# A change to a kernel

A Trainium2 kernel in Tile. Each change is traced through the code before it is run; then its result is given, and at the end why.

## The inputs

From the reference program:

~~~python
kernel_name = 'mk_gnn_preln_d1_gnn_r8_719f78'
~~~

The reference program's inputs, by name, type and shape:

~~~text
x: float32 [12500, 128]
src: int32 [212500]
dst: int32 [212500]
edge_attr_128: float32 [212500, 128]
edge_weight1: float32 [212500, 1]
L0_gnn_Wq: float32 [128, 128]
L0_gnn_bq: float32 [128]
L0_gnn_Wk: float32 [128, 128]
L0_gnn_bk: float32 [128]
L0_gnn_Wv: float32 [128, 128]
L0_gnn_bv: float32 [128]
L0_gnn_Wo: float32 [128, 128]
L0_gnn_bo: float32 [128]
L0_gnn_lam: float32 []
~~~

## The kernel

This version passes the check below. Parts that the changes do not touch are left out, as marked.

~~~python
from contextlib import ExitStack
import concourse.bass as bass
import concourse.tile as tile
from concourse import mybir
from concourse._compat import with_exitstack
F32 = mybir.dt.float32
BF = mybir.dt.bfloat16
I32 = mybir.dt.int32
AF = mybir.ActivationFunctionType
ALU = mybir.AluOpType
AX = mybir.AxisListType
PSUM = bass.MemoryType.PSUM
# ... lines 13 to 20 left out
def general_path(ctx: ExitStack, tc: tile.TileContext, x, src, dst, edge_attr,
                              edge_weight, Wq, bq, Wk, bk, Wv, bv, Wo, bo, lam, out):
    nc = tc.nc
    N, F = x.shape
    E = src.shape[0]
    P = 128
    NH = -(-N // P)
    NREST = N - (NH - 1) * P
    NPART, NFIN = 14, 7
    assert F == P and NH % NPART == 0 and NH % NFIN == 0
    J = E // P
    EREST = E - J * P
    B = 4
    assert J % B == 0 and 0 < EREST < P
    C = 16
# ... lines 36 to 38 left out
    R = 32
    LOG, ATT, DST = 24, 24, 25
    consts = ctx.enter_context(tc.tile_pool(name="consts", bufs=1))
# ... lines 42 to 45 left out
    jp = consts.tile([P, P], I32, name="jp")
    nc.gpsimd.iota(jp, pattern=[[1, P]], base=0, channel_multiplier=-1)
    ident = consts.tile([P, P], F32, name="ident")
    nc.vector.tensor_scalar(ident, jp, 0.0, None, op0=ALU.is_equal)
    ident_b = consts.tile([P, P], BF, name="ident_b")
    nc.vector.tensor_copy(ident_b, ident)
    ident_hi = consts.tile([P, P], BF, name="ident_hi")
    nc.vector.tensor_scalar(ident_hi, ident, float(P), None, op0=ALU.mult)
# ... lines 54 to 67 left out
    end = consts.tile([P, NH], F32, name="end")
# ... lines 69 to 83 left out
    nc.sync.dma_start(bqv[:, 1, :], bv[None, :])
    for b in range(B):
        nc.sync.dma_start(bk_row[:, b, :], bk[None, :])
        nc.sync.dma_start(bo_row[:, b, :], bo[None, :])
    with tc.tile_pool(name="wload", bufs=2) as wload, \
            tc.tile_pool(name="wps", bufs=2, space=PSUM) as wps:
        for w, to in ((Wq, wqv[:, 0, :]), (Wv, wqv[:, 1, :]), (Wk, wk), (Wo, wo)):
            w_in = wload.tile([P, F], F32, name="w_in")
            nc.sync.dma_start(w_in, w)
            w_ps = wps.tile([P, F], F32, name="w_ps")
            nc.tensor.transpose(w_ps, w_in, ident)
# ... lines 95 to 99 left out
    src_i = edges.tile([P, J + 1], I32, name="src_i")
    dst_i = edges.tile([P, J + 1], I32, name="dst_i")
# ... lines 102 to 105 left out
    with tc.tile_pool(name="prep", bufs=1) as prep:
        nc.vector.memset(dst_i[:, J:], 0)
        per_edge(dst, dst_i)
        part = prep.tile([P, J + 1], I32, name="part")
# ... lines 110 to 112 left out
        part = prep.tile([P, J + 1], I32, name="part2")
        nc.vector.tensor_single_scalar(part, dst_i, 7, op=ALU.logical_shift_right)
        nc.vector.tensor_copy(hi_b, part)
        per_edge(src, src_i)
        weight = prep.tile([P, J + 1], F32, name="weight")
        nc.vector.memset(weight[:, J:], 1.0)
        per_edge(edge_weight.rearrange("e o -> (e o)"), weight)
        lam_sb = prep.tile([P, 1], F32, name="lam_sb")
        nc.sync.dma_start(lam_sb, lam[None, :].to_broadcast([P, 1]))
        nc.gpsimd.tensor_tensor(att, weight, lam_sb.to_broadcast([P, J + 1]), op=ALU.pow)
        blank = prep.tile([P, C * R], F32, name="blank")
        nc.vector.memset(blank, 0.0)
        nc.sync.dma_start(ordered[4 * Q - SB:, :].rearrange("(p c) r -> p (c r)", p=P), blank)
# ... lines 126 to 135 left out
    with tc.tile_pool(name="node", bufs=2) as node, \
            tc.tile_pool(name="node_ps", bufs=2, space=PSUM) as node_ps, \
            tc.tile_pool(name="hist", bufs=4) as hist, \
            tc.tile_pool(name="hist_ps", bufs=1, space=PSUM) as hist_ps:
        for lo in range(0, NH, NPART):
# ... lines 141 to 149 left out
            for i in range(NPART):
# ... lines 151 to 154 left out
                nc.tensor.transpose(h_ps, h, ident)
# ... lines 156 to 176 left out
        before = hist.tile([P, 1], F32, name="before", bufs=1)
        nc.vector.tensor_copy(before, before_ps)
        nc.vector.tensor_scalar(end, upto, before, None, op0=ALU.add)
        nc.vector.tensor_sub(start, end, degree)
    def to_rows(pool, at, shape, name):
        p = shape[0]
        a = pool.tile([P] + shape[1:], I32, name=name + "_a")
        b = pool.tile([P] + shape[1:], I32, name=name + "_b")
        c = pool.tile([P] + shape[1:], I32, name=name + "_c")
# ... lines 186 to 192 left out
    with tc.tile_pool(name="work", bufs=3) as work, \
            tc.tile_pool(name="tables", bufs=3) as tables, \
            tc.tile_pool(name="edge_ps", bufs=1, space=PSUM) as edge_ps:
        whole = edge_attr[:J * P, :].rearrange("(p j) f -> p j f", p=P)
        table = start
        for j, nb, p in groups:
# ... lines 199 to 213 left out
            for b in range(nb):
# ... lines 215 to 217 left out
                nc.tensor.matmul(same_ps[:p, b, :p], lo_b[:p, j + b:j + b + 1].to_broadcast([p, p]),
                                 ident_b[:p, :p], start=True, stop=False)
                nc.tensor.matmul(same_ps[:p, b, :p], hi_b[:p, j + b:j + b + 1].to_broadcast([p, p]),
# ... lines 221 to 230 left out
                same = work.tile([P, P], F32, name="same", bufs=2)
# ... lines 232 to 240 left out
            place = work.tile([P, B], I32, name="place")
# ... lines 242 to 244 left out
            for b in range(nb):
                nc.tensor.transpose(eT_ps[:, b, :p], ea[:p, b, :], ident[:p, :p])
# ... lines 247 to 253 left out
            nc.vector.tensor_mul(prod[:p, :nb, 0:2, :], qq[:p, :nb, :, :],
                                 k_ps[:p, :nb, None, :].to_broadcast([p, nb, 2, F]))
# ... lines 256 to 261 left out
            nc.scalar.copy(line[:p, :nb, DST:],
                           dst_f[:p, j:j + nb, None].to_broadcast([p, nb, R - DST]))
# ... lines 264 to 271 left out
    NB = W // P
    lists = ordered.rearrange("(g s e c) r -> s e g (c r)", g=4, s=NS, e=P)
    kept = states.rearrange("(g s e c) r -> s e g c r", g=4, s=NS, e=P)
    with tc.tile_pool(name="scan", bufs=2) as scan, \
            tc.tile_pool(name="scan_ps", bufs=2, space=PSUM) as scan_ps, \
            tc.tile_pool(name="back_ps", bufs=2, space=PSUM) as back_ps:
        last_d, last_m, last_den, last_num = None, None, None, None
        for s in range(NS):
            ls = scan.tile([P, 4, C, R], F32, name="ls", bufs=3)
            nc.sync.dma_start(ls.rearrange("p g c r -> p g (c r)"), lists[s])
            for c0 in range(0, C, NB):
                logit = scan.tile([P, NB, 4 * R], F32, name="logit")
                weight = scan.tile([P, NB, 4 * R], F32, name="weight")
                node_id = scan.tile([P, NB, 4 * R], F32, name="node_id")
                for to, lo, n in ((logit, 0, R), (weight, ATT, 1), (node_id, DST, 1)):
                    nc.gpsimd.tensor_copy(
                        to.rearrange("p c (g r) -> p g c r", g=4),
                        ls[:, :, c0:c0 + NB, lo:lo + n].to_broadcast([P, 4, NB, R]))
# ... lines 290 to 292 left out
                for b in range(NB):
                    cols = slice(b * P, (b + 1) * P)
                    nc.tensor.transpose(l_ps[:, cols], logit[:, b, :], ident)
                    nc.tensor.transpose(a_ps[:, cols], weight[:, b, :], ident)
                    nc.tensor.transpose(d_ps[:, cols], node_id[:, b, :], ident)
# ... lines 298 to 330 left out
                for i, t in enumerate((m[:, 1:], den, num)):
                    t_ps = back_ps.tile([P, NB, 4, R], F32, name="t_ps")
                    for b in range(NB):
                        nc.tensor.transpose(t_ps[:, b].rearrange("p g r -> p (g r)"),
                                            t[:, b * P:(b + 1) * P], ident)
                    nc.scalar.copy(ts[:, :, :, i, :].rearrange("p g b r -> p b g r"), t_ps)
                nc.sync.dma_start(kept[s, :, :, c0:c0 + NB, :].rearrange("e g c r -> e g (c r)"),
                                  ts.rearrange("p g b i r -> p g (b i r)"))
    with tc.tile_pool(name="ends", bufs=1) as ends, \
            tc.tile_pool(name="fin", bufs=2) as fin, \
            tc.tile_pool(name="fin_ps", bufs=2, space=PSUM) as fin_ps:
        valid = ends.tile([P, 4, NH], F32, name="valid")
        pen = ends.tile([P, 4, NH], F32, name="pen")
        spot = ends.tile([P, 4, NH], I32, name="spot")
# ... lines 345 to 356 left out
        for lo in range(0, NH, NFIN):
# ... lines 358 to 365 left out
            for g in range(4):
                m_g = st[:, :, g, 0:LOG]
                nc.vector.tensor_add(m_g, m_g,
                                     pen[:, g, part, None].to_broadcast([P, NFIN, LOG]))
# ... lines 370 to 391 left out
            nc.vector.tensor_mul(score, score,
                                 some[:, part, None].to_broadcast([P, NFIN, HEADS]))
            h = fin.tile([P, NFIN, F], F32, name="h")
            nc.vector.tensor_mul(h.rearrange("p n (h d) -> p (n h) d", d=DIM),
                                 v_sb[:, part, :].rearrange("p n (h d) -> p (n h) d", d=DIM),
                                 score.rearrange("p n h -> p (n h)")[:, :, None]
                                 .to_broadcast([P, NFIN * HEADS, DIM]))
            y = fin.tile([P, NFIN, F], F32, name="y")
            for i in range(0, NFIN, B):
                nb = min(B, NFIN - i)
                h_ps = fin_ps.tile([P, B, P], F32, name="h_ps")
                for b in range(nb):
                    nc.tensor.transpose(h_ps[:, b, :], h[:, i + b, :], ident)
# ... lines 405 to 419 left out
@with_exitstack
def ordered_path(ctx: ExitStack, tc: tile.TileContext, flag, x, src, dst, edge_attr, edge_weight,
                 Wq, bq, Wk, bk, Wv, bv, Wo, bo, lam, out):
    nc = tc.nc
    N, F = x.shape
    E = src.shape[0]
    P = 128
    NI = -(-N // P)
    NP = P * NI
    BE, JN = 512, 4
    NB = -(-E // BE)
    S = 5
    T = (NB + S - 1) // S
    G = T - 1
    RB = 4
    RW = NB // RB
    RC = RB * BE
    EL = E - (NB - 1) * BE
    assert S * G + 1 == NB and NB % RB == 0 and EL % JN == 0
    W = 38
    K3 = 3 * W
    H3 = 3 * HEADS
    R = S * H3
    HEAD = 64
    NU, CU = NI // 2, 7
    CH = 2 * CU
    UN = 2 * P
    LAST = N // 2 - (NU - 1) * P
    assert NI % 2 == 0 and NU % CU == 0 and N % 2 == 0 and 96 <= LAST < P
    START, RATE, NEAR = round(G * BE * N / E), BE * N // E, 90
    PACE, CLOSE = BE * N / E, 60
    def parts_of(u):
        return [s for s in range(S)
                if (s == 0 or START * s - NEAR < UN * (u + 1))
                and (s == S - 1 or UN * u <= START * (s + 1) + NEAR)]
    def stored_at(u):
        of = parts_of(u)
        t = -(-(UN * (u + 1) + NEAR - START * of[0]) // RATE)
        return t + 2 if len(of) == 1 and t < T else None
    dram = ctx.enter_context(tc.tile_pool(name="dram", bufs=1, space=DRAM))
    q_table = dram.tile([NP, F], F32, name="q_table")
    q3_table = dram.tile([3 * NP, F], BF, name="q3_table")
    rel_d = dram.tile([NB, BE], BF, name="rel_d")
    base_d = dram.tile([NB], I32, name="base_d")
    far_d = dram.tile([NB * BE + JN], BF, name="far_d")
    sums = [dram.tile([NP, 2, 2 * H3], F32, name=f"sums{i}") for i in range(S)]
    consts = ctx.enter_context(tc.tile_pool(name="consts", bufs=1))
    jp = consts.tile([P, P], I32, name="jp")
    nc.gpsimd.iota(jp, pattern=[[1, P]], base=0, channel_multiplier=-1)
    ident = consts.tile([P, P], F32, name="ident")
    nc.vector.tensor_scalar(ident, jp, 0.0, None, op0=ALU.is_equal)
    third = consts.tile([P, 1], F32, name="third")
    threes = consts.tile([P, W], F32, name="threes")
    nc.gpsimd.iota(threes, pattern=[[3, W]], base=0, channel_multiplier=-1,
                   allow_small_or_imprecise_dtypes=True)
    blocks = consts.tile([RW, RB], F32, name="blocks")
    nc.gpsimd.iota(blocks, pattern=[[1, RB]], base=0, channel_multiplier=RB,
                   allow_small_or_imprecise_dtypes=True)
    nc.vector.tensor_scalar(threes, threes, 0.0, None, op0=ALU.is_le)
    nc.vector.tensor_reduce(third, threes, AX.X, ALU.add)
    before = consts.tile([P, 1], F32, name="before")
    nc.vector.tensor_scalar(before, third, -1.0, None, op0=ALU.mult)
    ones3 = consts.tile([3, P], BF, name="ones3")
    nc.vector.memset(ones3, 1.0)
    eps = consts.tile([P, 1], F32, name="eps")
    nc.vector.memset(eps, EPS)
    wq, wv, wk, wo = [consts.tile([P, F], F32, name=n) for n in ("wq", "wv", "wk", "wo")]
    b3 = consts.tile([3, 3, F], BF, name="b3")
    bv3, bk3, bo3 = [b3[:, i, None, :].to_broadcast([3, JN, F]) for i in range(3)]
    bq_all = consts.tile([P, F], F32, name="bq_all")
    inv = consts.tile([P, NI], F32, name="inv")
    shift = consts.tile([P, NI], F32, name="shift")
    blank = jp.bitcast(F32)[:, :2 * 2 * H3]
    src_i = consts.tile([P, NB, JN], I32, name="src_i")
    att_t = consts.tile([P, NB, JN], F32, name="att_t")
    K4 = 1 + S * JN
    shows = consts.tile([K4, JN, S, W], BF, name="shows")
    ends_t = [consts.tile([K4, P], BF, name=f"ends_t{i}") for i in range(2)]
    for to in ends_t:
        nc.vector.memset(to[0:1, :], 1.0)
# ... lines 500 to 506 stand in the diff
    edges = ctx.enter_context(ExitStack())
    gath = edges.enter_context(tc.tile_pool(name="gath", bufs=QQ))
    load = edges.enter_context(tc.tile_pool(name="load", bufs=2))
    pinned = {}
    def pin(inst):
        engine = str(inst.ins.engine)
        if engine in pinned:
            tc.add_manual_dep(inst.ins, pinned[engine], mybir.DependencyInfo(
                mybir.DependencyClass.NoSync, mybir.DependencyReason.DATA), reason="in order")
        pinned[engine] = inst.ins.name
        return inst
    def rows_in(to, t, q):
        top, cut = (RW - 1) * RC, 96
        pin(q.dma_start(to[0:cut, :], t[:cut * RC].rearrange("(r c) -> r c", c=RC)))
        pin(q.dma_start(to[cut:RW - 1, :], t[cut * RC:top].rearrange("(r c) -> r c", c=RC)))
        pin(q.dma_start(to[RW - 1:RW, :E - top], t[None, top:E]))
    qqs, st, eas, behind, base_v, places = {}, {}, {}, {}, {}, {}
    def block_rows(t):
        lo = t if t < G else t - 1
        return lo, slice(0, S * G) if t < G else slice(1, S * G + 1)
    def fetch(t):
        if t >= T:
            return
        far = load.tile([R, BE + 1], BF, name="far", bufs=4)
        lo = t * BE
        of = bass.AP(far_d.tensor, far_d.offset + lo, [[G * BE, S], [0, H3], [1, BE + 1]])
        pin(nc.sync.dma_start(far, of))
        _, base_v[t] = nc.values_load_multi_w_load_instructions(
            bases[0:1, t:t + (S - 1) * G + 1:G], engines=[mybir.EngineType.SP], min_val=0, max_val=N - 1,
            skip_runtime_bounds_check_because="the indices of nodes are below N")
        st[t] = dict(far=far)
    def fetch_places(t):
        if t >= G:
            return
        at, part = block_rows(t)
        relb = places[t] = load.tile([P, S, BE], BF, name="relb")
        pin(nc.sync.dma_start(relb, rel_d[part].rearrange("(s b) e -> s b e", b=G)
                              [None, :, at, :].to_broadcast([P, S, BE])))
    def fetch_rows(t, of=range(S)):
        if t >= G:
            return
        if 0 in of:
            st[t]["win"] = load.tile([K3, S, F], BF, name="win")
        for s in of:
            win = pin(nc.sync.dma_start(st[t]["win"][:, s, :],
                                        q3_table[bass.ds(base_v[t][s] * 3, K3), :]))
            apart(win, [term_stores[u] for u in units_of(s, t)])
    def units_of(s, t):
        at = PACE * (s * G + t)
        lo, hi = at - CLOSE, at + CLOSE + W
        return range(max(0, int(lo // UN)), min(NU - 1, int(hi // UN)) + 1)
    term_stores = {}
    def apart(inst, keep=()):
        tc.declare_no_dep(inst.ins, group="terms", keep=keep,
                          reason="rows of other nodes, as checked")
        tc.add_to_no_dep_group("terms", inst.ins)
    def put_terms(u, q3):
        put = pin(nc.sync.dma_start(
            q3_table[3 * u * UN:3 * (u + 1) * UN, :].rearrange("(p k) f -> p (k f)", k=6),
            q3.rearrange("p k t f -> p (k t f)")))
        apart(put)
        term_stores[u] = put.ins
    due_at = {}
    for t in range(G):
        for s in range(S):
            for u in units_of(s, t):
                due_at.setdefault(u, t)
    first_units = [u for u in sorted(due_at, key=lambda u: (due_at[u], u)) if due_at[u] < 5]
    other_units = [u for u in sorted(due_at, key=lambda u: (due_at[u], u)) if due_at[u] >= 5]
    def fetch_edges(t):
        if t < G:
            ea = eas[t] = load.tile([P, S, JN * F], F32, name="ea")
            pin(nc.sync.dma_start(
                ea, edge_attr[:end * BE, :].rearrange("(s b p j) f -> p s b (j f)", s=S, b=G, p=P)
                [:, :, t, :]))
    def gather(g, of=range(JN)):
        if g < end:
            if 0 in of:
                qqs[g] = gath.tile([P, JN, F], F32, name="qq")
            qq = qqs[g]
            s, t = g % S, g // S
            for j in of:
                at = raw_i[:, t, s, j:j + 1] if g < RAW else src_i[:, s * G + t, j:j + 1]
# ... lines 590 to 596 stand in the diff
                if (g - LOOK, j) in behind:
                    tc.add_manual_dep(rows.ins, behind[g - LOOK, j], mybir.DependencyInfo(
                        mybir.DependencyClass.Sync, mybir.DependencyReason.SCHED_ONLY),
                        reason="close behind the products")
    few, sums_of = {}, str(mybir.EngineType.DVE)
    def fetch_few():
        few["i"] = consts.tile([EL, 2], I32, name="few_i")
        for i, t in enumerate((src, dst)):
            pin(nc.sync.dma_start(few["i"][:, i:i + 1], t[end * BE:, None]))
    def gather_few():
        rows = gath.tile([P, JN, F], F32, name="qq")[:EL]
        few["q"], few["ea"] = rows[:, 0:2, :], rows[:, 2, :]
        pin(nc.sync.dma_start(few["ea"], edge_attr[end * BE:, :]))
        for i in range(2):
            pin(nc.gpsimd.indirect_dma_start(
                out=few["q"][:, i, :], out_offset=None, in_=q_table,
                in_offset=bass.IndirectOffsetOnAxis(ap=few["i"][:, i:i + 1], axis=0)))
    def units(t, lo, n, c):
        return t[lo * 2 * P:(lo + n) * 2 * P, :].rearrange("(u p k) c -> p u (k c)", p=P, k=2)
    def nodes_in(to, lo, n, q):
        to = to.rearrange("p (u k) f -> p u (k f)", k=2)
        full = min(lo + n, NU - 1) - lo
        if full < n:
            nc.gpsimd.memset(to[96:, full:, :], 0.0)
            pin(q.dma_start(to[:LAST, full, :],
                            x[(NU - 1) * 2 * P:, :].rearrange("(p k) f -> p (k f)", k=2)))
        pin(q.dma_start(to[:, :full, :], units(x, lo, full, F)))
    with tc.tile_pool(name="prep", bufs=1) as prep, \
            tc.tile_pool(name="node", bufs=2) as node, \
            tc.tile_pool(name="prep_ps", bufs=2, space=PSUM) as prep_ps, \
            tc.tile_pool(name="node_ps", bufs=3, space=PSUM) as node_ps:
        raw_r = prep.tile([S, LEAD * BE], I32, name="raw_r", tag="dst")
        pin(nc.sync.dma_start(raw_r, bass.AP(src.tensor, src.offset, [[G * BE, S], [1, LEAD * BE]])))
        w_in = prep.tile([P, 4, F], F32, name="w_in")
        pin(nc.sync.dma_start(w_in[:, 0, :], Wq))
        xq = prep.tile([P, NI, F], F32, name="xq")
        LOADS = [0, 2, 4] + list(range(CU, NU + 1, CU))
        for lo, hi in zip(LOADS, LOADS[1:]):
            nodes_in(xq[:, 2 * lo:2 * hi, :], lo, hi - lo, nc.sync)
            if lo == 0:
                pin(nc.sync.dma_start(bq_all, bq[None, :].to_broadcast([P, F])))
        def show():
            of = prep.tile([K4, JN, S, W], F32, name="of_f", tag="of", bufs=2)
            nc.gpsimd.iota(of, pattern=[[1, JN], [JN, S], [0, W]], base=1, channel_multiplier=-1,
                           allow_small_or_imprecise_dtypes=True)
            row = prep.tile([1, JN, S, W], F32, name="of_row", tag="of", bufs=2)
            nc.gpsimd.iota(row, pattern=[[0, JN], [0, S], [1, W]], base=1, channel_multiplier=0,
# ... lines 644 to 680 stand in the diff
                nc.gpsimd.tensor_tensor(weight, weight, lam_sb.to_broadcast([RW, RC]), op=ALU.pow)
        def turn_edges(of, to, which=range(RB)):
            cols = of.rearrange("r (a p j) -> r a j p", a=RB, j=JN)
            for a in which:
                t_ps = prep_ps.tile([P, JN, RW], F32, name="t_ps")
                for j in range(JN):
                    pin(nc.tensor.transpose(t_ps[:, j, :], cols[:, a, j, :], ident[:RW, :RW]))
                pin(nc.scalar.copy(to[:, a:NB:RB, :], t_ps.rearrange("p j r -> p r j")))
        src_f = src_r.bitcast(F32)
        def of_tile():
            return prep.tile([P, RC], BF, name="of", bufs=2)[:RW]
        def edges_0():
            pin(nc.vector.tensor_copy(src_f, src_r))
        def edges_1():
            turn_edges(src_f, src_i)
        def edges_2():
            turn_edges(weight, att_t)
        def edges_3():
            for i, lo in enumerate((1, BE, HEAD, 0)):
                pin(nc.vector.tensor_copy(marks[:, i], dst_r[:, lo:lo + (RB - 1) * BE + 1:BE]))
            pin(nc.sync.dma_start(base_d.rearrange("(r a) -> r a", a=RB),
                                  dst_r[:, 1:RC + 1:BE]))
            rel_b = of_tile().rearrange("r (a e) -> r a e", a=RB)
            for a in range(RB):
                pin(nc.vector.tensor_scalar(
                    rel_b[:, a].rearrange("r (j p) -> r p j", j=JN),
                    dst_r[:, 1 + a * BE:1 + (a + 1) * BE].rearrange("r (p j) -> r p j", j=JN),
                    marks[:, 0, a:a + 1], 1.0, op0=ALU.subtract, op1=ALU.add))
            pin(nc.sync.dma_start(rel_d.rearrange("(r a) e -> r a e", a=RB), rel_b))
            pin(nc.sync.dma_start(bases, base_d[None, :]))
        def edges_4():
            cuts = of_tile()
            pin(nc.vector.tensor_tensor(cuts, dst_r[:, 1:], dst_r[:, :RC], op=ALU.is_gt))
            far_b = of_tile()
            pin(nc.scalar.mul(far_b, cuts, -FAR))
            pin(nc.sync.dma_start(far_d[:NB * BE].rearrange("(r c) -> r c", c=RC), far_b))
            pin(nc.sync.dma_start(far_d[None, NB * BE:], far_b[0:1, 0:JN]))
            pin(nc.vector.scalar_tensor_tensor(cuts, dst_r[:, 1:], 0.0, dst_r[:, :RC], op0=ALU.add,
                                               op1=ALU.is_lt, accum_out=worst))
        def turn_w(i, to):
            w_ps = prep_ps.tile([P, F], F32, name="t_ps")
            pin(nc.tensor.transpose(w_ps, w_in[:, i, :], ident))
            pin(nc.scalar.copy(to, w_ps))
        def turn_ws():
            for i, to in ((1, wv), (2, wk), (3, wo)):
                turn_w(i, to)
        def biases():
            terms = prep.tile([1, 3, 3, F], BF, name="terms")
            rest = prep.tile([1, 3, F], F32, name="rest")
            pin(nc.vector.tensor_copy(terms[:, 0], b_row))
            pin(nc.vector.tensor_sub(rest, b_row, terms[:, 0]))
            pin(nc.vector.tensor_copy(terms[:, 1], rest))
            pin(nc.vector.tensor_sub(terms[:, 2], rest, terms[:, 1]))
            for i in range(3):
                pin(nc.sync.dma_start(b3[i:i + 1], terms[:, i]))
        GN = -(-NI // JN)
        NT = NI + RAW * JN
        invs = prep.tile([P, RAW * JN], F32, name="invs")
        shifts = prep.tile([P, RAW * JN], F32, name="shifts")
        def tile_at(i):
            return xq[:, i, :] if i < NI else qqs[(i - NI) // JN][:, (i - NI) % JN, :]
        def columns(of, more, lo, hi):
            return of[:, lo:hi] if lo < NI else more[:, lo - NI:hi - NI]
        def count(i):
            batch = batches[0]
            lo, hi = batch
            if i == lo:
                made["stats"] = node.tile([P, CH, 6], F32, name="stats", bufs=2)
            pin(nc.vector.bn_stats(made["stats"][:, i - lo, :], tile_at(i)))
            if i < hi - 1:
                return
            batches.pop(0)
            n = hi - lo
            stats = made["stats"][:, :n]
            sums3 = node.tile([P, 3, CH], F32, name="sums3", bufs=2)[:, :, :n]
            total, apart, sq = sums3[:, 0], sums3[:, 1], sums3[:, 2]
            pin(nc.vector.tensor_add(total, stats[:, :, 1], stats[:, :, 4]))
            pin(nc.vector.tensor_sub(apart, stats[:, :, 1], stats[:, :, 4]))
            pin(nc.vector.tensor_add(sq, stats[:, :, 2], stats[:, :, 5]))
            pin(nc.vector.scalar_tensor_tensor(apart, apart, F / 4.0, apart, op0=ALU.mult,
                                               op1=ALU.mult))
            pin(nc.vector.tensor_add(sq, sq, apart))
            measured.append((lo, hi, total, sq))
        def ready():
            while measured:
                lo, hi, total, sq = measured.pop(0)
                of = columns(inv, invs, lo, hi)
                pin(nc.scalar.activation(of, sq, AF.Sqrt, bias=eps, scale=1.0 / F))
                pin(nc.vector.reciprocal(of, of))
                pin(nc.vector.scalar_tensor_tensor(columns(shift, shifts, lo, hi), total, -0.5, of,
                                                   op0=ALU.mult, op1=ALU.mult))
        hTs = {}
        def tiles_of(g):
            if g >= GN:
                return range(NI + (g - GN) * JN, NI + (g - GN + 1) * JN)
            return range(g * JN, min(NI, (g + 1) * JN))
        def rectify(g):
            for i in tiles_of(g):
                pin(nc.scalar.activation(tile_at(i), tile_at(i), AF.Relu,
                                         bias=columns(shift, shifts, i, i + 1),
                                         scale=columns(inv, invs, i, i + 1)))
        def turn_h(g):
            n = len(tiles_of(g))
            h_ps = node_ps.tile([P, JN, P], F32, name="h_ps")
            for b, i in enumerate(tiles_of(g)):
                pin(nc.tensor.transpose(h_ps[:, b, :], tile_at(i), ident))
            hT = hTs[g] = node.tile([P, JN, P], F32, name="hT", bufs=2)
            pin(nc.scalar.copy(hT[:, :n], h_ps[:, :n]))
        def nodes_q(g):
            n = len(tiles_of(g))
            q_ps = node_ps.tile([P, JN, F], F32, name="q_ps")
            for b in range(n):
                pin(nc.tensor.matmul(q_ps[:, b, :], hTs[g][:, b, :], wq, start=(b == 0),
                                     stop=(b == n - 1)))
            q = xq[:, g * JN:g * JN + n, :] if g < GN else qqs[g - GN]
            pin(nc.vector.tensor_add(q, q_ps[:, :n], bq_all[:, None, :].to_broadcast([P, n, F])))
            if g < GN:
                pin(nc.sync.dma_start(units(q_table, g * 2, n // 2, F),
                                      q.rearrange("p (u k) f -> p u (k f)", k=2)))
            del hTs[g]
        q3s = {}
        def terms_of(u, half):
            q = xq[:, 2 * u:2 * u + 2, :]
            if half == 0:
                q3 = q3s[u] = node.tile([P, 2, 3, F], BF, name="q3", bufs=3)
                pin(nc.scalar.copy(q3[:, :, 0, :], q))
                pin(nc.vector.tensor_sub(q, q, q3[:, :, 0, :]))
            else:
                q3 = q3s.pop(u)
                pin(nc.scalar.copy(q3[:, :, 1, :], q))
                pin(nc.vector.tensor_sub(q3[:, :, 2, :], q, q3[:, :, 1, :]))
                put_terms(u, q3)
        side = {10: edges_0, 13: edges_1, 16: turn_ws, 17: biases, 19: powers_of_weights}
        turn_w(0, wq)
        made = {}
        bounds = [0, 4, 8] + list(range(20, NI, 12)) + [NI] + list(range(NI + 8, NT, 8)) + [NT]
        batches = list(zip(bounds, bounds[1:]))
        counted, measured = [0], []
        def count_upto(upto):
            while counted[0] < min(upto, NT):
                count(counted[0])
# ... lines 822 to 829 stand in the diff
            if 0 <= g + 1 < GN + RAW:
# ... lines 831 to 838 stand in the diff
                side[g]()
            if g == 16:
                fetch_edges(0)
                fetch_few()
            r = g - GN
            if r == -1:
                for b in range(RAW, LOOK):
                    gather(b)
                gather_few()
                edges_3()
            if r >= 0 and r < len(new):
                terms_of(new[r], 0)
            if 0 < r <= len(new):
                terms_of(new[r - 1], 1)
            if r == 3:
                fetch_places(0)
            if r == 4:
                edges_4()
                fetch(0)
            if r == 6:
                edges_2()
    fin = ctx.enter_context(tc.tile_pool(name="fin", bufs=2))
    def unit_in(to, u):
        to = to.rearrange("p k f -> p (k f)")
        if u < NU - 1:
            pin(nc.sync.dma_start(to, units(x, u, 1, F)[:, 0, :]))
        else:
            pin(nc.vector.memset(to[96:, :], 0.0))
            pin(nc.sync.dma_start(to[:LAST, :],
                                  x[u * UN:, :].rearrange("(p k) f -> p (k f)", k=2)))
    def scores_of(ab, score):
        pin(nc.vector.tensor_add(ab[:, :, 0, :], ab[:, :, 0, :], ab[:, :, 1, :]))
        den, num = ab[:, :, 0, 0:H3], ab[:, :, 0, H3:]
        pin(nc.vector.tensor_scalar(den, den, 1e-30, None, op0=ALU.max))
        pin(nc.vector.reciprocal(den, den))
        pin(nc.vector.tensor_mul(num, num, den))
        pin(nc.vector.tensor_add(score, num[:, :, 0:HEADS], num[:, :, HEADS:2 * HEADS]))
        pin(nc.vector.tensor_add(score, score, num[:, :, 2 * HEADS:]))
    class Nodes:
        def __init__(self, of):
            self.of = of
            self.n = 2 * len(of)
            self.h = self.hT = None
        def load_x(self, to=None):
            self.x = fin.tile([P, JN, F], F32, name="x_in", bufs=5) if to is None else to
            for i, u in enumerate(self.of):
                unit_in(self.x[:, 2 * i:2 * i + 2, :], u)
        def load_sums(self, to=None, more=None):
            self.ab = fin.tile([P, JN, 2, 2 * H3], F32, name="ab", bufs=3) if to is None else to
            for i, u in enumerate(self.of):
                both = slice(2 * i, 2 * i + 2)
                of = parts_of(u)
                def rows(s):
                    return (sums[s][u * UN:(u + 1) * UN].rearrange("(p k) i c -> p k (i c)", p=P))
                pin(nc.sync.dma_start(self.ab[:, both].rearrange("p k i c -> p k (i c)"), rows(of[0])))
                if len(of) > 1:
                    pin(nc.scalar.dma_start(more[:, both].rearrange("p k i c -> p k (i c)"), rows(of[1])))
        def normalize(self, lo, hi):
            if lo == 0 and self.h is None:
                self.h = fin.tile([P, JN, F], F32, name="h", bufs=4)
            for b in range(lo, min(hi, self.n)):
                n = 2 * self.of[b // 2] + b % 2
                pin(nc.scalar.activation(self.h[:, b, :], self.x[:, b, :], AF.Relu,
                                         bias=shift[:, n:n + 1], scale=inv[:, n:n + 1]))
        def scores(self):
            n = self.n
            score = self.score = fin.tile([P, JN, HEADS], F32, name="score")
            scores_of(self.ab[:, :n], score[:, :n])
        def turn(self, to):
            for b in range(self.n):
                pin(nc.tensor.transpose(to[:, b, :], self.h[:, b, :], ident))
            if self.hT is None:
                self.hT = fin.tile([P, JN, P], F32, name="hT")
            pin(nc.scalar.copy(self.hT[:, :self.n], to[:, :self.n]))
        def product(self, to, bias, w):
            pin(nc.tensor.matmul(to[:, :self.n, :], ones3, bias[:, :self.n, :], start=True, stop=False))
            for b in range(self.n):
                pin(nc.tensor.matmul(to[:, b, :], self.hT[:, b, :], w, start=False,
                                     stop=(b == self.n - 1)))
        def project_v(self, to):
            self.held = to
            self.product(to, bv3, wv)
        def weigh(self, to):
            pin(nc.vector.tensor_mul(
# ... lines 923 to 925 left out
                .to_broadcast([P, self.n * HEADS, DIM])))
# ... lines 927 to 937 left out
        def store(self):
            for i, u in enumerate(self.of):
# ... lines 940 to 949 left out
    rest = [u for _, u in todo] + [u for u in range(NU) if stored_at(u) is None]
    rest = [Nodes(rest[i:i + 2]) for i in range(0, len(rest), 2)]
    with tc.tile_pool(name="work", bufs=2) as work, \
            tc.tile_pool(name="scan", bufs=2) as scan, \
            tc.tile_pool(name="ps", bufs=1, space=PSUM) as ps:
# ... lines 955 to 965 left out
        def turn(g):
            eT_ps = ps.tile([P, JN, P], F32, name="eT_ps", bufs=1)
            for j in range(JN):
                pin(nc.tensor.transpose(eT_ps[:, j, :], eas[g // S][:, g % S, j * F:(j + 1) * F], ident))
# ... lines 970 to 988 left out
        def logits(g):
# ... lines 990 to 996 left out
            pin(nc.vector.tensor_mul(prod[:, :, 0:2, :],
                                     qqs[g][:, :, None, :].to_broadcast([P, JN, 2, F]),
# ... lines 999 to 1007 left out
        ends_ab = scan.tile([P, len(rest) * JN, 2, 2 * H3], F32, name="ends_ab", bufs=1)
# ... lines 1009 to 1015 left out
        def turn_logits(t):
            l_ps = small([R, P, JN], "l_ps")
            for j in range(JN):
                pin(nc.tensor.transpose(l_ps[:, :, j], lTs[t][:, j].rearrange("p s c -> p (s c)"),
                                        ident))
# ... lines 1021 to 1025 left out
        def logits_few():
            eT_ps = small([P, EL], "few_ps")
            pin(nc.tensor.transpose(eT_ps, few["ea"], ident[:EL, :EL]))
# ... lines 1029 to 1041 left out
            pin(nc.tensor.transpose(l_ps, l, ident[:EL, :EL]))
# ... lines 1043 to 1090 left out
        def examine():
            n = 5
            seen = scan.tile([RW, n, RB], F32, name="seen", bufs=1)
# ... lines 1094 to 1102 left out
            pin(nc.vector.tensor_scalar(seen[:, 4], worst.to_broadcast([RW, RB]), 0.5, None,
                                        op0=ALU.is_gt))
            some = scan.tile([RW, 1], F32, name="some", bufs=1)
            pin(nc.vector.tensor_reduce(some, seen.rearrange("r i a -> r (i a)"), AX.X, ALU.max))
            some_ps = small([1, RW], "some_ps")
            pin(nc.tensor.transpose(some_ps, some, ident[:RW, :RW]))
# ... lines 1109 to 1123 left out
        def turn_max(t):
# ... lines 1125 to 1127 left out
            for j in range(JN):
                pin(nc.tensor.transpose(m_ps[:n, j, :], d["m"][:, j:width:JN], ident[:R, :R]))
        def powers(t):
            d = st[t]
            back = d["back"] = work.tile([P, JN, S, 2, H3], F32, name="back")
# ... lines 1133 to 1141 left out
        def weigh_powers(t):
# ... lines 1143 to 1146 left out
            pin(nc.vector.tensor_mul(back[:n, :, :, 1, :], back[:n, :, :, 0, :],
                                     att[:n].to_broadcast([n, JN, S, H3])))
# ... lines 1149 to 1163 left out
        def to_rows(t):
# ... lines 1165 to 1167 left out
            for i, (lo, _) in enumerate(trios):
# ... lines 1169 to 1176 left out
        def put_rows(t, of=range(S)):
            for i, (lo, own) in enumerate(trios):
# ... lines 1179 to 1189 left out
        def later(f, t, *more):
            if 0 <= t < T:
                f(t, *more)
# ... lines 1193 to 1221 left out
        assert len(rest) <= len(starts)
# ... lines 1223 to 1225 left out
        def begin_rest(at):
            if at in turned:
                late.update(zip(turned[at], halves(len(turned[at]))))
            for r, (of, begin) in enumerate(zip(rest, starts)):
# ... lines 1230 to 1237 left out
            if at == BEGIN - 1:
                for of in rest:
                    of.more = None
                    if any(len(parts_of(u)) > 1 for u in of.of):
                        more = gath.tile([P, JN, F], F32, name="qq").rearrange("p j f -> p (j f)")
                        of.more = more[:, :of.n * 4 * H3].rearrange(
                            "p (k i c) -> p k i c", k=of.n, i=2)
                        pin(nc.gpsimd.memset(of.more, 0.0))
        banks = []
        def hold(of, apart=False):
# ... lines 1248 to 1267 left out
        for g in range(end):
            s, t = g % S, g // S
            nodes_before(t, s)
            gather(g + LOOK)
# ... lines 1272 to 1321 left out
            if g < S:
                of = [u for u in range(NU) if g in parts_of(u)]
                pin(nc.scalar.dma_start(
                    sums[g][of[0] * UN:(of[0] + len(of)) * UN].rearrange(
                        "(n p) i c -> p n (i c)", p=P),
                    blank[:, None, :].to_broadcast([P, 2 * len(of), 2 * 2 * H3])))
# ... lines 1328 to 1334 left out
        hold(rest[0], True)
# ... lines 1336 to 1352 left out
        for r, of in enumerate(rest):
            of.load_sums(ends_ab[:, r * JN:r * JN + of.n], of.more)
        hold(rest[1])
        more_banks()
        for r in (2, 3):
            hold(rest[r])
        banks.append(last_pair.held)
        hold(rest[4])
# ... lines 1361 to 1364 left out
        ab = ends_ab[:, :sum(of.n for of in rest)]
        for r, of in enumerate(rest):
            if of.more is not None:
                some = ends_ab[:, r * JN:r * JN + of.n]
                pin(nc.vector.tensor_add(some, some, of.more))
        score = scan.tile([P, len(rest) * JN, HEADS], F32, name="end_score", bufs=1)
        scores_of(ab, score[:, :ab.shape[1]])
        for r, of in enumerate(rest):
            of.score = score[:, r * JN:(r + 1) * JN]
        for r in range(len(rest) + 2):
            if r < len(rest):
                rest[r].weigh(rest[r].held)
            if 0 <= r - 1 < len(rest):
                rest[r - 1].turn(small([P, JN, P], "node_ps"))
            if 0 <= r - 2:
                rest[r - 2].project_o(small([P, JN, F], "node_ps"))
                rest[r - 2].add_x(nc.vector)
                rest[r - 2].store()
@with_exitstack
def kernel_body(ctx: ExitStack, tc: tile.TileContext, x, src, dst, edge_attr,
                              edge_weight, Wq, bq, Wk, bk, Wv, bv, Wo, bo, lam, out):
    nc = tc.nc
    given = (x, src, dst, edge_attr, edge_weight, Wq, bq, Wk, bk, Wv, bv, Wo, bo, lam, out)
    flags = ctx.enter_context(tc.tile_pool(name="flags", bufs=1))
    flag = flags.tile([1, 1], I32, name="flag")
    ordered_path(tc, flag, *given)
    other = nc.values_load(flag[0:1, 0:1], min_val=0, max_val=1)
    with tc.If(other != 0):
        general_path(tc, *given)
_INS = ['x', 'src', 'dst', 'edge_attr_128', 'edge_weight1', 'L0_gnn_Wq', 'L0_gnn_bq', 'L0_gnn_Wk',
        'L0_gnn_bk', 'L0_gnn_Wv', 'L0_gnn_bv', 'L0_gnn_Wo', 'L0_gnn_bo', 'L0_gnn_lam']
_OUTS = [((12500, 128), 'float32')]
def kernel(**inputs):
# ... lines 1398 to 1408 left out
    for i, (shape, dtype) in enumerate(_OUTS):
# ... lines 1410 to 1416 left out
~~~

## The check

Each version is built for the chip and then run in the instruction-level simulator with its race detector on. The run must end, and the outputs must be finite and agree with the reference within bounds. A version can fail by a data race, a semaphore race, a deadlock, NaN or inf, wrong values, a read of memory that it has not written, or a refusal by the build. The simulator fills memory that was never written with NaN and refuses most reads of bytes that still belong to an earlier tile. Tile gives a tile its slot at its first write; tiles of one tag take their slots in the order in which the code first writes them, while other ready work may be reordered; a deadlock over slots is found when the kernel is built.

## Change 1, to the kernel above

~~~diff
--- before.py
+++ after.py
@@ -500,7 +500,7 @@
     bases = consts.tile([1, NB], I32, name="bases")
     marks = consts.tile([RW, 4, RB], F32, name="marks")
     worst = consts.tile([RW, 1], F32, name="worst")
-    LEAD, RAW = 2, 6
+    LEAD, RAW, AHEAD = 2, 10, 11
     raw_i = consts.tile([P, LEAD, S, JN], I32, name="raw_i")
     LOOK, QQ, BEGIN = 20, 22, 12
     end = S * G
@@ -590,7 +590,7 @@
                 rows = pin(nc.gpsimd.indirect_dma_start(
                     out=qq[:, j, :], out_offset=None, in_=x if g < RAW else q_table,
                     in_offset=bass.IndirectOffsetOnAxis(ap=at, axis=0)))
-                if g < RAW:
+                if g < RAW and g * JN + j >= AHEAD:
                     tc.add_manual_dep(rows.ins, pinned[sums_of], mybir.DependencyInfo(
                         mybir.DependencyClass.Sync, mybir.DependencyReason.SCHED_ONLY),
                         reason="one for each group of nodes")
@@ -644,37 +644,38 @@
                            allow_small_or_imprecise_dtypes=True)
             nc.vector.tensor_scalar(shows, of, 0.0, -1.0, op0=ALU.is_equal, op1=ALU.mult)
             nc.vector.tensor_copy(shows[0:1], row)
-        show()
-        def raw_indices():
-            of = prep.tile([S, LEAD, P, JN], F32, name="raw_f", tag="weight")
-            for t in range(LEAD):
-                pin(nc.vector.tensor_copy(
-                    of[:, t], raw_r.rearrange("s (t p j) -> s t p j", t=LEAD, j=JN)[:, t]))
-                t_ps = prep_ps.tile([P, JN, S], F32, name="t_ps")
-                for j in range(JN):
-                    pin(nc.tensor.transpose(t_ps[:, j, :], of[:, t, :, j], ident[:S, :S]))
-                pin(nc.vector.tensor_copy(raw_i[:, t], t_ps.rearrange("p j s -> p s j")))
-        raw_indices()
+        raw_f = prep.tile([S, LEAD, P, JN], F32, name="raw_f", tag="weight")
+        def raw_indices(t):
+            pin(nc.vector.tensor_copy(
+                raw_f[:, t], raw_r.rearrange("s (t p j) -> s t p j", t=LEAD, j=JN)[:, t]))
+            t_ps = prep_ps.tile([P, JN, S], F32, name="t_ps")
+            for j in range(JN):
+                pin(nc.tensor.transpose(t_ps[:, j, :], raw_f[:, t, :, j], ident[:S, :S]))
+            pin(nc.vector.tensor_copy(raw_i[:, t], t_ps.rearrange("p j s -> p s j")))
+        raw_indices(0)
+        for i in range(AHEAD):
+            gather(i // JN, [i % JN])
         src_r = prep.tile([RW, RC], I32, name="src_r")
         weight = prep.tile([RW, RC], F32, name="weight", tag="weight")
         dst_r = prep.tile([RW, RC + 1], I32, name="dst_r", tag="dst")
         rest = E - (RW - 1) * RC
-        pin(nc.vector.memset(src_r[96:, rest:], 0))
-        pin(nc.vector.memset(weight[96:, rest:], 1.0))
-        pin(nc.vector.memset(dst_r[96:, 1 + rest:], N))
-        pin(nc.vector.memset(dst_r[:, 0:1], -1))
-        nc.vector.memset(blank, 0.0)
-        rows_in(src_r, src, nc.sync)
-        for i, w in enumerate((Wv, Wk, Wo)):
-            pin(nc.sync.dma_start(w_in[:, i + 1, :], w))
-        rows_in(dst_r[:, 1:], dst, nc.sync)
-        pin(nc.sync.dma_start(dst_r[1:, 0:1], dst[RC - 1:(RW - 1) * RC:RC, None]))
-        rows_in(weight, edge_weight.rearrange("e o -> (e o)"), nc.sync)
         lam_sb = prep.tile([RW, 1], F32, name="lam_sb")
-        pin(nc.sync.dma_start(lam_sb, lam[None, :].to_broadcast([RW, 1])))
         b_row = prep.tile([1, 3, F], F32, name="b_row")
-        for i, b in enumerate((bv, bk, bo)):
-            pin(nc.sync.dma_start(b_row[:, i, :], b[None, :]))
+        def load_edges():
+            pin(nc.vector.memset(src_r[96:, rest:], 0))
+            pin(nc.vector.memset(weight[96:, rest:], 1.0))
+            pin(nc.vector.memset(dst_r[96:, 1 + rest:], N))
+            pin(nc.vector.memset(dst_r[:, 0:1], -1))
+            nc.vector.memset(blank, 0.0)
+            rows_in(src_r, src, nc.sync)
+            for i, w in enumerate((Wv, Wk, Wo)):
+                pin(nc.sync.dma_start(w_in[:, i + 1, :], w))
+            rows_in(dst_r[:, 1:], dst, nc.sync)
+            pin(nc.sync.dma_start(dst_r[1:, 0:1], dst[RC - 1:(RW - 1) * RC:RC, None]))
+            rows_in(weight, edge_weight.rearrange("e o -> (e o)"), nc.sync)
+            pin(nc.sync.dma_start(lam_sb, lam[None, :].to_broadcast([RW, 1])))
+            for i, b in enumerate((bv, bk, bo)):
+                pin(nc.sync.dma_start(b_row[:, i, :], b[None, :]))
         def powers_of_weights():
             lam_v = nc.values_load(lam_sb[0:1, 0:1].bitcast(I32))
             with tc.If(lam_v != 0x3F800000):
@@ -822,8 +823,10 @@
                 counted[0] += 1
         count_upto(8)
         ready()
+        raw_indices(1)
+        show()
+        load_edges()
         new = list(first_units)
-        assert RAW * JN < GN
         for g in range(-2, GN + max(RAW, len(new) + 1)):
             if g + 2 < GN + RAW:
                 rectify(g + 2)
@@ -831,8 +834,10 @@
                 turn_h(g + 1)
             if 0 <= g < GN + RAW:
                 nodes_q(g)
-            if 0 <= g < RAW * JN:
-                gather(g // JN, [g % JN])
+            if 0 <= g < GN:
+                more = RAW * JN - AHEAD
+                for i in range(AHEAD + g * more // GN, AHEAD + (g + 1) * more // GN):
+                    gather(i // JN, [i % JN])
             ready()
             count_upto(4 * (g + 8))
             if g in side:
~~~

### Trace

1. The hunks in order.
- Hunk 1: `RAW` 6 to 10, new `AHEAD` = 11. Touches `invs`, `shifts` ([P, 40]), `NT`, `bounds`, the `raw_i` index, tag `qq` (`QQ` = 22).
- Hunk 2: the manual edge to the last DVE instruction is dropped for gathers with `g * JN + j` < 11.
- Hunk 3: `show()` moves later; `raw_f` (tag `weight`) is hoisted; `raw_indices(t)` is split; 11 gathers come early; the edge loads go into `load_edges` (tags `dst`, `weight`, `src_r`, `w_in`, `lam_sb`, `b_row`, and the view `blank`).
- Hunk 4: `raw_indices(1)`, `show()`, `load_edges()` follow `count_upto(8)`/`ready()`; an assert is removed.
- Hunk 5: the other 29 gathers are spread over g = 0..GN-1.

2. Numbers. N = 12500, P = 128: NI = 98, GN = 25, NT = 98 + 40 = 138. `bounds` = [0, 4, 8, 20, 32, ..., 92, 98, 106, 114, 122, 130, 138]. The largest batch is 12, under CH = 14. The raw batches are 8 wide, and the last, 130..138, takes `more[:, 32:40]`, inside [P, 40].

3. Index range of `raw_i[:, t, s, j]`. For g < 10, t = g // 5 is 0 or 1 and s is 0..4; `raw_i` is [P, 2, 5, 4]. `raw_r` row s starts at s·G·BE and covers blocks t = 0, 1, matching block `s * G + t`. RAW = 10 fills LEAD·S exactly, with no overrun.

4. Are the indices written before the gathers read them? The early gathers i = 0..10 have g = 0, 1, 2, so t = 0, written by `raw_indices(0)` on the line above. t = 1 is first read at g = 5 (i = 20), inside the loop, after `raw_indices(1)`. Closed by code order, which Tile turns into waits on `raw_i`.

5. Coverage of the spread. more = 29. Trip 0: range(11, 12). Trip 6: 174//25 = 6, 203//25 = 8, range(17, 19). Trip 12: 348//25 = 13, 377//25 = 15, range(24, 26). Trip 24: 696//25 = 27, range(38, 40). The ranges tile 11..39 once each. `if 0 in of` makes `qqs[g]` at each j = 0, before j = 1..3.

6. Does `count(i)` read a raw tile before its gather is traced? `count_upto(4 * (g + 8))` follows the gathers of the same trip. After trip g the raw tiles counted number 4g + 32 − 98 = 4g − 66; those gathered number 11 + (g+1)·29//25.
- g = 17: 2 counted, 11 + 20 = 31 gathered.
- g = 22: 22 counted, 37 gathered.
- g = 24: 30 counted, 40 gathered.
- g = 27: the count caps at 138.
The gathers lead on every trip, so `qqs` holds the key and the bytes are written.

7. Are `invs`/`shifts` ready for `rectify(g + 2)`? At trip g, counting stands at 4(g+7) from the end of trip g−1, but `ready()` of trip g−1 ran before that count, so prepared batches end at or below 4(g+6). Group GN+b is rectified at trip 23 + b, limit 4(29 + b), and needs raw tiles to 98 + 4b + 4.
- b = 0: limit 116, batch ends 106.
- b = 6: limit 140 capped to 138, needs 126, batch ends 130.
- b = 9 (trip 32): batch ends 138, counted at trip 27, prepared at trip 28.
The loop runs to GN + max(10, len(new)+1) ≥ 35, so `nodes_q(34)` is reached.

8. Slots of tag `qq`. Ten raw tiles, then at r = −1 `range(RAW, LOOK)` gives ten more, then `gather_few` one: 21 tiles against 22 slots. The passing code had 6 + 14 + 1 = 21. First writes run in order 0..19, then few. No extra slot is needed.

9. Tag `weight`, one slot, `raw_f` then `weight`. The last readers of `raw_f` are the transposes of `raw_indices(1)`. The first write of `weight` is `memset(weight[96:, rest:], 1.0)` in `load_edges`, traced after. Could the pinned chains close a cycle? DVE order: stats of tiles 0..7, copy to `raw_f[:, 1]`, copy from `t_ps`, then the memsets. The PE transposes need the `raw_f` copy and a `t_ps` slot, whose earlier users (`raw_indices(0)`, `turn_w(0, wq)`) have readers traced earlier. Every edge points backward in trace order; no cycle.

10. Tag `dst`, one slot, `raw_r` then `dst_r`. The last read of `raw_r` is the DVE copy in `raw_indices(1)`; the memsets of `dst_r` follow it in the DVE chain. The SP loads of `dst_r` wait for that copy, which waits for the `xq` loads traced earlier on SP. The first `q_table` store on SP comes at trip 0, behind `load_edges`, and nothing in `load_edges` depends on it.

11. First reads of the moved loads. `edges_0` (10), `turn_ws` (16), `biases` (17), `powers_of_weights` (19) and `edges_3` all run in the loop, after `load_edges`. `turn_w(0, wq)` reads `w_in[:, 0]`, loaded outside the diff. `shows` is read after the `prep` block; lines there are left out, and `show()` precedes them. `blank` aliases `jp`; its memset follows the read by `ident` on the same tile, as a tracked write after read.

12. The dropped edge. Its class is `Sync` and its reason `SCHED_ONLY`, pacing a gather behind DVE. The early gathers read `x` in DRAM, which nothing printed writes, and `raw_i`, and write fresh `qq` tiles. No data order rests on it. For i ≥ 11 `pinned[sums_of]` names an earlier traced DVE instruction, so the edge points backward.

13. GpSimd neighbours. The iotas of `show()` now follow 11 gathers in trace; they write `of` and `row` (tag `of`, two slots), which the gathers do not touch. `of_tile` uses the same tag later, in `edges_3`, after the DVE readers of both. The Trainium skill, page DMA: Bandwidth & Descriptors, places indirect DMA on GpSimd, where it stays.

14. In-place use of raw tiles 6..9. `rectify` and `nodes_q` overwrite `qqs[g - GN]` after all four gathers; `gather` takes `x` for g < RAW and `q_table` otherwise, consistently with `RAW`. `gather(10..19)` at trip 24 is traced after `nodes_q(24)` stores the last `q_table` rows and before `terms_of` alters `xq`. `src_i` is written at trip 13.

15. Space. `invs` and `shifts` grow by 16 floats each, 128 bytes a partition together; the total cannot be formed from the printed lines. PSUM tags are unchanged.

16. No fault was found on any traced path. The riskiest new access is the first write of `weight` and `dst_r` into slots still held by `raw_f` and `raw_r`; it is closed by `raw_indices(1)` standing before `load_edges()`. The forecast is a pass.

Verdict before the run: it passes the check (chance of passing: 85 in 100).

### Result

The version passed the check. It also gave the right result on a Trainium2 chip.

## Why change 1 passed

A near version was refused by the build:

~~~text
AssertionError: matmul: lhsT has dtype dt.int32 and rhs dt.float32; when either input is float32 or float32r both must have the same dtype (the compiler back end fails NEFF generation with NCC_IBIR034 "Mixing of 32-bit and non-32-bit Matmult inputs not supported"); tensor_copy one operand into a tile of the other's dtype
  line 1418, in kernel: kernel_body(tc, *args)
  line 1395, in kernel_body: ordered_path(tc, flag, *given)
  line 655, in ordered_path: raw_indices(0)
  line 653, in raw_indices: pin(nc.tensor.transpose(t_ps[:, j, :], raw_f[:, t, :, j], ident[:S, :S]))
~~~

From that version to this one:

~~~diff
--- before.py
+++ after.py
@@ -645,5 +645,5 @@
             nc.vector.tensor_scalar(shows, of, 0.0, -1.0, op0=ALU.is_equal, op1=ALU.mult)
             nc.vector.tensor_copy(shows[0:1], row)
-        raw_f = prep.tile([S, LEAD, P, JN], I32, name="raw_f", tag="weight")
+        raw_f = prep.tile([S, LEAD, P, JN], F32, name="raw_f", tag="weight")
         def raw_indices(t):
             pin(nc.vector.tensor_copy(
~~~

Two places could have broken.

**Dtype of the hoisted tile.** `raw_f = prep.tile([S, LEAD, P, JN], F32, name="raw_f", tag="weight")` feeds `nc.tensor.transpose(t_ps[:, j, :], raw_f[:, t, :, j], ident[:S, :S])`, and `ident` is F32. The rule comes from the message: when either matmul input is float32, both must have the same dtype. The near version differs only in `I32` on that line. It was refused at `raw_indices(0)` with lhsT int32 against rhs float32, so no program was built. The kernel before the change was protected the same way, since its `of` tile was F32. With F32, the copy from `raw_r` converts the indices and the copy into `raw_i` converts them back. The Trainium skill, page VectorE: DVE Perf Modes, says integer operands are exact below 2^24, and node indices stay below 12500.

**Shared slots.** `raw_f` and `weight` share one slot, as do `raw_r` and `dst_r`. The code puts `raw_indices(1)` before `load_edges()`, so the last readers of the old tiles (the DVE copy out of `raw_r`, the TensorE transposes of `raw_f`) are traced before the pinned DVE memsets. The reverse order would likely deadlock at build (not run).

The gathers 0..10 read only `raw_i[:, 0]`, and the spread covers 11..39 once each, ahead of `count`.

The trace in hindsight. Steps 9 and 10 found the order that guards the shared slots, though no run shown tests the reverse order: `raw_indices(1)` precedes `load_edges()`, which frees both shared slots. Steps 4 to 7 recount correctly, including 31, 37 and 40 gathered against 2, 22 and 30 counted. No step checked that `raw_f` and `ident` share a dtype in the transpose, which is the point on which the near version was refused. Step 11 rested on left-out lines for the readers of `shows`. Step 15 could not form the space total; the successful build settles that the tiles fit, and that the slots of steps 8 to 10 give no deadlock.

To carry over. When a tile that feeds a TensorE transpose is hoisted or redeclared, check its dtype against the identity: beside a float32 `ident`, integer indices cannot be fed as int32; here they are first copied into a float32 tile. When loads move past a shared one-slot tag, check that the earlier tile's last reader is traced before the later tile's first write.
